# A change to a kernel

A Trainium2 kernel in Tile for eight cores. Each change is traced through the code before it is run; then its result is given, and at the end why.

## The inputs

From the reference program:

~~~python
kernel_name = 'mk_prb_d2_jaxref_r8_97765e'
~~~

The reference program's inputs, by name, type and shape, before any split over the cores:

~~~text
L0_attn_x: bfloat16 [4, 1024, 128]
L0_attn_wq: bfloat16 [128, 128]
L0_attn_aq: bfloat16 [16, 128]
L0_attn_bq: bfloat16 [128, 16]
L0_attn_wk: bfloat16 [128, 128]
L0_attn_ak: bfloat16 [16, 128]
L0_attn_bk: bfloat16 [128, 16]
L0_attn_wv: bfloat16 [128, 128]
L0_attn_av: bfloat16 [16, 128]
L0_attn_bv: bfloat16 [128, 16]
L0_attn_wo: bfloat16 [128, 128]
L0_attn_ao: bfloat16 [16, 128]
L0_attn_bo: bfloat16 [128, 16]
L0_ffn_Wr: bfloat16 [128, 8]
L0_ffn_W1: bfloat16 [8, 128, 512]
L0_ffn_W2: bfloat16 [8, 512, 128]
L0_ffn_W3: bfloat16 [8, 128, 512]
L1_attn_W: bfloat16 [768, 128]
L1_attn_b: bfloat16 [768]
L1_attn_Wd: bfloat16 [128, 256]
L1_ffn_gate_w: bfloat16 [128, 8]
L1_ffn_gate_b: bfloat16 [8]
L1_ffn_w1: bfloat16 [8, 128, 512]
L1_ffn_b1: bfloat16 [8, 512]
L1_ffn_w2: bfloat16 [8, 512, 128]
L1_ffn_b2: bfloat16 [8, 128]
~~~

## The kernel

This version passes the check below. Parts that the changes do not touch are left out, as marked.

~~~python
import concourse.bass as bass
from concourse import mybir
from concourse.masks import make_identity
AF = mybir.ActivationFunctionType
ALU = mybir.AluOpType
BF = mybir.dt.bfloat16
F32 = mybir.dt.float32
U32 = mybir.dt.uint32
AX = mybir.AxisListType
ET = mybir.EngineType
GROUPS = [
    [(0, 0, 512)],
# ... lines 13 to 19 left out
def kernel(tc, ins, outs):
    nc = tc.nc
    V, S, G, T = nc.vector, nc.scalar, nc.gpsimd, nc.tensor
    with tc.sbuf_pool(name="cst", bufs=1) as cst, tc.sbuf_pool(name="wk", bufs=2) as wk:
        _body(tc, nc, V, S, G, T, cst, wk, ins, outs)
def _body(tc, nc, V, S, G, T, cst, wk, ins, outs):
    ins = {k: v[tuple(slice(None) for _ in v.shape)] for k, v in ins.items()}
    def sb(name, shape, dt=F32):
        return cst.tile(list(shape), dt, name=name)
    ld = nc.sync.dma_start
# ... lines 30 to 34 left out
    W1 = sb("W1", [128, 8, 512], BF)
    W3 = sb("W3", [128, 8, 512], BF)
    W2 = sb("W2", [128, 8, 4, 128], BF)
    U1 = sb("U1", [128, 8, 512], BF)
    U2 = sb("U2", [128, 8, 4, 128], BF)
    x_src = ins["L0_attn_x"].rearrange("b (m h q c) d -> (b h) m q (c d)", h=2, q=16, c=4)
    for h in range(2):
        [nc.scalar, nc.sync][h].dma_start(out=x_all[:, 4 * h:4 * h + 4, :].rearrange("p c d -> p (c d)"), in_=x_src[h])
    def ld_w(i):
        n = "kqvo"[i]
# ... lines 45 to 61 stand in the diff
    wd = sb("wd", [128, 256], BF)
    ld(out=wd[:], in_=ins["L1_attn_Wd"])
    gb_b = sb("gb_b", [128, 8], BF)
    ld(out=gb_b[:], in_=ins["L1_ffn_gate_b"].unsqueeze(0).partition_broadcast(128).rearrange("p o e -> p (o e)"))
    b2_b = sb("b2_b", [16, 128], BF)
    for k in range(2):
        ld(out=b2_b[8 * k:8 * k + 8], in_=ins["L1_ffn_b2"])
    bg_b = sb("bg_b", [128, 6], BF)
# ... lines 70 to 76 stand in the diff
    make_identity(nc, id_f[:])
    id_b = sb("id_b", [128, 128], BF)
    G.tensor_copy(id_b[:], id_f[:])
    msk2 = sb("msk2", [128, 2, 64], BF)
    G.memset(msk2[:], 1.0)
    G.affine_select(out=msk2[:], in_=msk2[:], pattern=[[64, 2], [1, 64]], compare_op=ALU.is_ge, fill=0.0, base=0, channel_multiplier=-1)
# ... lines 83 to 87 left out
    kmask = sb("kmask", [128, 4])
    msk = sb("msk", [128, 1, 64], BF)
# ... lines 90 to 93 left out
        V.tensor_scalar(out=rs, in0=mv, scalar1=1e-5, scalar2=None, op0=ALU.add)
        S.activation(rs, rs, AF.Ln)
        S.activation(rs, rs, AF.Exp, scale=-0.5)
    def ln_apply(eng, out, x, m, r):
        eng.tensor_scalar(out=out, in0=x, scalar1=m, scalar2=r, op0=ALU.subtract, op1=ALU.mult)
    def router(lg, x32, wr, name, bias=None, eps=False, use_tanh=False):
        l = sb(name + "l", [128, 4, 8])
        if bias is None:
            V.tensor_copy(l[:], lg[:])
        else:
            V.tensor_tensor(out=l[:], in0=lg[:], in1=bias.unsqueeze(1).broadcast_to([128, 4, 8]), op=ALU.add)
        mx = sb(name + "mx", [128, 4, 8])
        ix = sb(name + "ix", [128, 4, 8], U32)
        for c in range(4):
            V.max(out=mx[:, c, :], in_=l[:, c, :])
        ex = sb(name + "ex", [128, 4, 8])
        V.tensor_tensor(out=ex[:], in0=mx[:], in1=mx[:, :, 0:1].broadcast_to([128, 4, 8]), op=ALU.subtract)
        for c in range(4):
            V.max_index(out=ix[:, c, :], in_max=mx[:, c, :], in_values=l[:, c, :])
        ixf = sb(name + "ixf", [128, 4, 2])
        V.tensor_copy(ixf[:], ix[:, :, 0:2])
        cb = sb(name + "cb", [128, 4, 8])
        cb2 = sb(name + "cb2", [128, 4, 8])
        io = iota8[:].unsqueeze(1).broadcast_to([128, 4, 8])
        for k, t in ((0, cb), (1, cb2)):
            V.tensor_tensor(out=t[:], in0=io, in1=ixf[:, :, k:k + 1].broadcast_to([128, 4, 8]), op=ALU.is_equal)
        yield
        if use_tanh:
            S.activation(ex[:], ex[:], AF.Tanh, scale=0.5)
        else:
            S.activation(ex[:], ex[:], AF.Exp)
        yield
        if use_tanh:
            om = sb(name + "om", [128, 4, 8])
            V.tensor_scalar(out=om[:], in0=ex[:], scalar1=-1.0, scalar2=1.0, op0=ALU.mult, op1=ALU.add)
            V.reciprocal(om[:], om[:])
            V.scalar_tensor_tensor(out=ex[:], in0=ex[:], scalar=1.0, in1=om[:], op0=ALU.add, op1=ALU.mult)
        den = sb(name + "den", [128, 4, 1])
        V.tensor_tensor(out=den[:], in0=ex[:, :, 0:1], in1=ex[:, :, 1:2], op=ALU.add)
        if eps:
            sm = sb(name + "sm", [128, 4, 1])
            V.reduce_sum(out=sm[:], in_=ex[:], axis=AX.X)
            V.scalar_tensor_tensor(out=den[:], in0=sm[:], scalar=1e-9, in1=den[:], op0=ALU.mult, op1=ALU.add)
        V.reciprocal(den[:], den[:])
        w = sb(name + "w", [128, 4, 2])
        V.tensor_tensor(out=w[:], in0=ex[:, :, 0:2], in1=den[:].broadcast_to([128, 4, 2]), op=ALU.mult)
        for k, t in ((0, cb), (1, cb2)):
            V.tensor_tensor(out=t[:], in0=t[:], in1=w[:, :, k:k + 1].broadcast_to([128, 4, 8]), op=ALU.mult)
        V.tensor_tensor(out=cb[:], in0=cb[:], in1=cb2[:], op=ALU.add)
        yield cb
    cbd = nc.dram_tensor("cbd", [8, 512], F32)
    with tc.manual_schedule(engines={ET.Activation, ET.PE, ET.DVE, ET.Pool, ET.SP}):
# ... lines 146 to 148 left out
        V.reduce_sum(out=kmask[:], in_=id_f[:].rearrange("p (i j d) -> p j i d", j=4, d=8), axis=AX.XY)
# ... lines 150 to 154 left out
        G.memset(perm[:], 0.0)
        for k in range(2):
            G.tensor_copy(perm[:, k, :].rearrange("p (i jj r) -> p i jj r", jj=2, r=16)[:, :, :, 0:8], id_b[:].rearrange("p (i k jj d) -> p k i jj d", k=2, jj=2, d=8)[:, k])
        V.reduce_sum(out=den01[:, 0:1], in_=id_f[:].rearrange("p (a t r) -> p t a r", t=2, r=8)[:, 1], axis=AX.XY)
        V.tensor_scalar(out=den01[:, 1:2], in0=den01[:, 0:1], scalar1=-1.0, scalar2=1.0, op0=ALU.mult, op1=ALU.add)
        for t in range(2):
            G.tensor_copy(dperm[:].rearrange("p (a t r) -> p t a r", t=2, r=8)[:, t], id_f[:].rearrange("p (a t r) -> p t a r", t=2, r=8)[:, 1])
# ... lines 162 to 172 stand in the diff
            def warm(n):
                for _ in range(n):
                    T.matmul(wmt[0][:, 0:128], lhsT=id_b[:], rhs=id_b[:], start=True, stop=True)
# ... lines 176 to 178 left out
            def fold_a(lo, hi, ev):
                bt = bank("bt", (16, 4, 128), BF)
                fold_t.append(bt)
                for i in range(lo, hi):
                    T.transpose(bt[:, i, :], b4[:, i, :], id_b[:])
                ev(bT[:, lo:hi], bt[:, lo:hi])
            def fold_b(lo, hi, ev):
                wt = bank("wt", (128, 4, 128))
                for i in range(lo, hi):
                    T.matmul(wt[:, i, :], lhsT=w4[:, i, :], rhs=id_b[:], start=True, stop=False)
                    T.matmul(wt[:, i, :], lhsT=a4[:, i, :], rhs=bT[:, i, :], start=False, stop=True)
                ev(WT[:, lo:hi], wt[:, lo:hi])
            def s_16th(o, i):
                S.activation(o, i, AF.Copy, scale=1.0 / 16)
            def v_16th(o, i):
# ... lines 194 to 202 left out
            for h in range(2):
                lo, hi = 4 * h, 4 * h + 4
# ... lines 205 to 208 left out
                ln_rs(mva[:, lo:hi, 1:2], rsa[:, lo:hi])
                if h == 0:
                    s_16th(bT[:, 0:2], fold_t[0][:, 0:2])
            V.scalar_tensor_tensor(out=nmr[:, 0:2], in0=mva[:, 0:2, 0:1], scalar=-1.0, in1=rsa[:, 0:2], op0=ALU.mult, op1=ALU.mult)
            for c in range(2):
                S.activation(xna[:, c, :], x_all[:, c, :], AF.Identity, bias=nmr[:, c, :], scale=rsa[:, c, :])
# ... lines 215 to 221 stand in the diff
                pta = bank("pta", (128, 4, 128), BF)
                for c in range(4):
                    T.transpose(pta[:, c, :], xna[:, 4 * h + c, :], id_b[:])
                V.tensor_copy(xaT[:, h, :].rearrange("d (p c) -> d c p", c=4), pta[:])
                warm(3)
            xo16 = sb("xo16", [128, 512], BF)
            KT = sb("KT", [128, 1024], BF)
            KTm = sb("KTm", [128, 4, 1024], BF)
            def kview(t, h):
                return t.rearrange("d (m h r) -> d m h r", h=2, r=64)[:, :, h, :]
            pks = []
            for h in range(2):
# ... lines 234 to 339 stand in the diff
            xn = sb("xn", [128, 4, 128])
            xo32 = sb("xo32", [128, 4, 128])
            wr = sb("wr", [128, 2, 8])
            WgT = sb("WgT", [128, 6, 128], BF)
            WdT = sb("WdT", [128, 2, 128], BF)
            Wo = sb("Wo", [128, 2, 128], BF)
            y_sb = sb("y_sb", [128, 4, 128])
            cns, st8 = [], {}
            def own():
                V.tensor_copy(x_own[:], x_all[:, bass.ds(4 * h_v, 4), :])
                V.tensor_copy(mvo[:], mva[:, bass.ds(4 * h_v, 4), 0:1])
                V.tensor_copy(rso[:], rsa[:, bass.ds(4 * h_v, 4), :])
# ... lines 352 to 359 stand in the diff
                    T.transpose(pt[:, c, :], xn[:, c, :], id_f[:])
                V.tensor_copy(xo32[:], pt[:])
            def values(n):
                pv = bank("pv", (128, 4, 128))
                for k in range(4):
                    kb = 4 * n + k
                    for h in range(2):
                        T.matmul(pv[64 * h:64 * h + 64, k, :], lhsT=xaT[:, h, 64 * kb:64 * kb + 64], rhs=WT[:, 2, :], start=True, stop=True)
                pvr = pv[:].rearrange("p k (i j d) -> p k i j d", j=4, d=8)
                for j in range(4):
                    o = 16 * (j % 2)
                    V.tensor_copy(vaug[:, 4 * n:4 * n + 4, j, :, o:o + 8], pvr[:, :, :, j, :])
            def ktm(j):
                V.tensor_scalar(out=KTm[:, j, :], in0=KT[:], scalar1=kmask[:, j:j + 1], scalar2=None, op0=ALU.mult)
            def logits0(lo, hi):
                if lo == 0:
                    st8["lg"] = bank("lgt", (128, 4, 8))
# ... lines 377 to 383 stand in the diff
                    ld(out=U1[:, e:e + 4], in_=ins["L1_ffn_w1"][e:e + 4].rearrange("e d f -> d e f"))
                    ld(out=U2[:, e:e + 4], in_=ins["L1_ffn_w2"][e:e + 4].rearrange("e (p b) d -> p e b d", b=4))
            def router_act():
                next(st8["r"])
            def router_end():
                st8["cb"] = next(st8["r"])
            def combine_bcast():
                cbT_p = bank("cbT_p", (8, 4, 128))
# ... lines 392 to 400 stand in the diff
                for k in range(6):
                    T.transpose(wgp[:, k, :], wg[:, k, :], id_b[:])
                V.tensor_copy(WgT[:], wgp[:])
            def l1_wd():
                wdp = bank("wdp", (128, 2, 128), BF)
                for k in range(2):
                    T.transpose(wdp[:, k, :], wd[:, 128 * k:128 * k + 128], id_b[:])
                V.tensor_scalar(out=WdT[:], in0=wdp[:], scalar1=0.5, scalar2=None, op0=ALU.mult)
            def out_weights():
# ... lines 410 to 413 left out
            def norm_a(k):
                dt_ = bank("dt_", (128, 4, 8))
                for c in range(4):
                    T.matmul(dt_[:, c, :], lhsT=cds[k][:, c::4], rhs=id_f[:, 8::16], start=True, stop=True)
                rd = wk.tile([128, 4, 8], F32, name="rd", tag="rd")
                V.reciprocal(rd[:], dt_[:])
                st8["rd%d" % k] = dt_
                rdx = wk.tile([128, 4, 8, 16], F32, name="rdx", tag="f32", bufs=3)
                V.tensor_copy(rdx[:], rd[:].unsqueeze(3).broadcast_to([128, 4, 8, 16]))
                st8["rdx%d" % k] = rdx
# ... lines 424 to 428 left out
            def check_a():
# ... lines 430 to 439 left out
            def check_c():
                st8["n_ok"] = nc.values_load(nok[:], min_val=0, max_val=8192)
            lnd, rbs, cnl = {}, {}, {}
            def last_ln(h):
                lnd[h] = wk.tile([128, 2, 128], F32, name="lnd", tag="f32", bufs=3)
                S.activation(lnd[h][:], cur["ctx"][:].rearrange("k (p c) -> k c p", c=4)[:, 2 * h:2 * h + 2], AF.Ln, scale=den01[:, 0:1], bias=den01[:, 1:2])
            def last_perm(h):
# ... lines 447 to 457 stand in the diff
                V.tensor_tensor(out=cnl[h][:], in0=cur["ctx"][:].rearrange("k (p c) -> k c p", c=4)[:, 2 * h:2 * h + 2], in1=rbs[h][:], op=ALU.mult)
            def norm_rb(k):
                st8["rb"] = rb = bank("rb")
                for c in range(4):
                    T.matmul(rb[:, 128 * c:128 * c + 128], lhsT=st8["rdx%d" % k][:, c].rearrange("p a r -> p (a r)"), rhs=id_f[:], start=True, stop=True)
            def norm_b(k):
                norm_rb(k)
                rb = st8["rb"]
                cn = sb("cn%d" % len(cns), [128, 4, 128], BF)
                V.tensor_tensor(out=cn[:], in0=cds[k][:].rearrange("k (p c) -> k c p", c=4), in1=rb[:].rearrange("k (c p) -> k c p", c=4), op=ALU.mult)
                cns.append(cn)
            def l1_consts():
                G.tensor_scalar(out=bgh[:], in0=bg_b[:], scalar1=0.5, scalar2=None, op0=ALU.mult)
                G.tensor_scalar(out=bgp[:], in0=bg_b[:], scalar1=0.5, scalar2=None, op0=ALU.add)
                G.tensor_copy(gbf[:], gb_b[:])
                G.tensor_copy(b1f[:], b1_b[:])
                G.memset(C[:], 1.0)
                G.memset(lnb[:], -11.512925464970229)
            lnb = sb("lnb", [128, 1])
            bgh = sb("bgh", [128, 6])
# ... lines 478 to 496 stand in the diff
                qt = sb("qt", [128, 4])
                V.tensor_copy(qt[:].unsqueeze(1), qt2[:, one(h_v, 1), :])
                kt = pt_([128, 1024], "kt")
# ... lines 500 to 506 stand in the diff
                mx = sb("mx", [128, 4, 4, 4])
# ... lines 508 to 515 stand in the diff
                    V.tensor_copy(Kc[:].unsqueeze(1), KTm[:, one(j, 1), :])
                    V.tensor_scalar(out=ma[:], in0=kt[:], scalar1=qt[:, one(qc, 1)], scalar2=-1e30, op0=ALU.is_gt, op1=ALU.mult)
                    for i in range(4):
                        for n in range(2):
                            sq = bank("sq")
                            T.matmul(sq[:], lhsT=Qc[32 * i:32 * i + 32, :], rhs=Kc[32 * i:32 * i + 32, 512 * n:512 * n + 512], start=True, stop=True)
                            V.tensor_tensor(out=ss[:, 512 * n:512 * n + 512], in0=sq[:], in1=ma[:, 512 * n:512 * n + 512], op=ALU.add)
                        V.reduce_max(out=mxf[:, one(qj, 1), i:i + 1], in_=ss[:].unsqueeze(1), axis=AX.X)
                pcs = sb("pcs", [128, 3, 4, 4, 4], BF)
                for t in range(3):
# ... lines 526 to 545 stand in the diff
                    for t in range(3):
                        V.tensor_copy(Z[:].rearrange("q c (i g d) -> q c g i d", g=4, d=8)[:, :, one(jn, 1), :, t], pcs[:, t, :, one(j, 1), :])
                    pz_ = bank("pz_")
                    for c in range(4):
                        T.matmul(pz_[:, 128 * c:128 * c + 128], lhsT=Z[:, c, :], rhs=id_b[:], start=True, stop=True)
                    V.scalar_tensor_tensor(out=q2[:], in0=QT[:], scalar=keep[:, one(jn, 1)], in1=pz_[:], op0=ALU.mult, op1=ALU.add)
                    V.tensor_scalar(out=k2[:].unsqueeze(1), in0=KTm[:, one(j, 1), :], scalar1=kmask[:, one(jn, 1)], scalar2=None, op0=ALU.add)
                    ctx = bankc("ectx")
                    T.matmul(ctx[:], lhsT=zz[:], rhs=QT[:], start=True, stop=False, skip_group_check=True)
                    with tc.For_i(0, 8) as kb:
# ... lines 556 to 558 left out
                        for i in range(4):
                            sc = bank("esc")
                            T.matmul(sc[:], lhsT=kk[32 * i:32 * i + 32, :], rhs=q2[32 * i:32 * i + 32, :], start=True, stop=True)
                            V.tensor_scalar(out=se[:], in0=sc[:], scalar1=0.0, scalar2=None, op0=ALU.min)
                            S.activation(P[:, i, :], se[:], AF.Exp, scale=1.0 / 8.0 ** 0.5)
                        V.tensor_tensor(out=P[:], in0=P[:], in1=mk[:].broadcast_to([128, 4, 512]), op=ALU.mult)
                        for i in range(4):
                            T.matmul(ctx[32 * i:32 * i + 32, :], lhsT=vv[:, i, :], rhs=P[:, i, :], start=False, stop=False, skip_group_check=True)
                    V.tensor_tensor(out=ecd[:, one(j // 2, 1), :], in0=ecd[:, one(j // 2, 1), :], in1=ctx[:].unsqueeze(1), op=ALU.add)
                for k in range(2):
# ... lines 569 to 672 stand in the diff
                V.tensor_scalar(out=rs1[:], in0=mv1[:, :, 1:2], scalar1=1e-5, scalar2=None, op0=ALU.add)
            def ln2_rs():
                S.activation(rs1[:], rs1[:], AF.Ln)
                S.activation(rs1[:], rs1[:], AF.Exp, scale=-0.5)
            def ln2_stats():
                for h in range(2):
                    ln2_copy(h)
# ... lines 680 to 707 stand in the diff
            tail_proj(1, 1, cnl[1], True)
            check_b()
            for h in range(2):
# ... lines 711 to 726 stand in the diff
            xp16 = sb("xp16", [128, 4, 128], BF)
            xp32 = sb("xp32", [128, 4, 128])
            V.tensor_copy(xp16[:, 0:2], pt1[0][:])
            S.copy(xp16[:, 2:4], pt1[1][:])
            for k in range(2):
                V.tensor_copy(xp32[:, 2 * k:2 * k + 2], pt1[k][:])
            xpl = xp16[:].rearrange("d c p -> d p c")
            xpc = xp16[:].rearrange("d c p -> d (c p)")
# ... lines 735 to 746 stand in the diff
                e, f = divmod(b, 4)
                if f == 0:
                    ys[e] = bank2("y", (128, 4, 128))
                y = ys[e]
                ac = accs.pop(b)
# ... lines 752 to 755 left out
            def l1_comb(e):
                y = ys[e]
                for c in range(4):
                    V.scalar_tensor_tensor(out=(ob if e == 7 else x1)[:, c, :], in0=y[:, c, :], scalar=l1["cb"][:, c, e:e + 1], in1=x1[:, c, :], op0=ALU.mult, op1=ALU.add)
            Ft = sb("Ft", [128, 2, 512])
            Ut = sb("Ut", [128, 2, 512])
            gts = [(g, k) for k in (2, 0, 1) for g in range(2)]
# ... lines 763 to 780 stand in the diff
                if k == 1:
                    V.scalar_tensor_tensor(out=Ut[:, g, :], in0=t[:], scalar=1.0, in1=sgs[g][:], op0=ALU.add, op1=ALU.mult)
# ... lines 783 to 793 left out
            def logits1(lo, hi):
                if lo == 0:
                    l1["lg"] = bank2("lg1", (128, 4, 8))
                for c in range(lo, hi):
                    T.matmul(l1["lg"][:, c, :], lhsT=xp32[:, c, :], rhs=wr[:, 1, :], start=True, stop=True)
            def route_a():
                l1["r"] = router(l1["lg"], xp32, wr[:, 1, :], "r1", bias=gbf[:], eps=True, use_tanh=True)
                next(l1["r"])
            def route_b():
                next(l1["r"])
# ... lines 804 to 810 stand in the diff
                while w:
                    o = pt_[:, :, :, 0:w] if w > 1 else ex[:, 1].unsqueeze(3)
                    G.tensor_tensor(out=o, in0=pt_[:, :, :, 0:w], in1=pt_[:, :, :, w:2 * w], op=ALU.mult)
                    w //= 2
            def scan(out, g):
                V.tensor_tensor_scan(out=out[:, g, :], data0=Ft[:, g, :], data1=Ut[:, g, :], initial=0.0, op0=ALU.mult, op1=ALU.add)
# ... lines 817 to 852 left out
            for n in range(6):
# ... lines 854 to 862 left out
                warm(4)
            route_b()
# ... lines 865 to 871 stand in the diff
                18: [lambda: scan(hb, 1)],
# ... lines 873 to 879 stand in the diff
                        (recv,) = cc.sems
                        cc.remote_dma_broadcast_einops(exg[:], ex[:].rearrange("p a g m -> p (a g m)"), remote_sem=recv, repeat="R p f -> S p R f")
# ... lines 882 to 890 left out
            with tc.collective(replica_groups=[list(range(8))], shared_outs=[og[:]], sems=1) as cc:
                (recv,) = cc.sems
                cc.remote_dma_broadcast_einops(og[:], ob[:].rearrange("p c d -> p (c d)"), remote_sem=recv, repeat="R p f -> S p R f")
# ... lines 894 to 898 left out
~~~

## The check

Each version is built for the chip and then run in the instruction-level simulator with its race detector on. The run must end, and the outputs must be finite and agree with the reference within bounds. A version can fail by a data race, a semaphore race, a deadlock, NaN or inf, wrong values, a read of memory that it has not written, or a refusal by the build. The simulator fills memory that was never written with NaN and refuses most reads of bytes that still belong to an earlier tile. Tile gives a tile its slot at its first write; tiles of one tag take their slots in the order in which the code first writes them, while other ready work may be reordered; a deadlock over slots is found when the kernel is built.

## Change 1, to the kernel above

~~~diff
--- before.py
+++ after.py
@@ -45,17 +45,18 @@
         ld(out=w4[:, i, :], in_=ins["L0_attn_w" + n])
         ld(out=b4[:, i, :], in_=ins["L0_attn_b" + n])
         ld(out=a4[:, i, :], in_=ins["L0_attn_a" + n])
-    def ld_w13(e, n):
-        ld(out=W1[:, e:e + n], in_=ins["L0_ffn_W1"][e:e + n].rearrange("e d f -> d e f"))
-        ld(out=W3[:, e:e + n], in_=ins["L0_ffn_W3"][e:e + n].rearrange("e d f -> d e f"))
+    def ld_e(W, n, lo, hi):
+        ld(out=W[:, lo:hi], in_=ins["L0_ffn_" + n][lo:hi].rearrange("e d f -> d e f"))
     ld_w(0)
     ld_w(1)
+    ld_e(W1, "W1", 0, 2)
     ld_w(2)
     ld(out=wr_b[:, 0, :], in_=ins["L0_ffn_Wr"])
-    ld_w13(0, 2)
+    ld_e(W1, "W1", 2, 4)
+    ld_e(W1, "W1", 4, 8)
     ld_w(3)
+    ld_e(W3, "W3", 0, 4)
     ld(out=W2[:, 0:4], in_=ins["L0_ffn_W2"][0:4].rearrange("e (p b) d -> p e b d", b=4))
-    ld_w13(2, 2)
     ld(out=wr_b[:, 1, :], in_=ins["L1_ffn_gate_w"])
     wg = sb("wg", [128, 6, 128], BF)
     ld(out=wg[:], in_=ins["L1_attn_W"].rearrange("(k p) d -> p k d", p=128))
@@ -70,7 +71,7 @@
     ld(out=bg_b[:], in_=ins["L1_attn_b"].rearrange("(k p) -> p k", p=128))
     b1_b = sb("b1_b", [128, 8, 4], BF)
     ld(out=b1_b[:], in_=ins["L1_ffn_b1"].rearrange("e (p b) -> p e b", b=4))
-    ld_w13(4, 4)
+    ld_e(W3, "W3", 4, 8)
     ld(out=W2[:, 4:8], in_=ins["L0_ffn_W2"][4:8].rearrange("e (p b) d -> p e b d", b=4))
     vaug = sb("vaug", [128, 8, 4, 4, 32], BF)
     id_f = sb("id_f", [128, 128])
@@ -162,11 +163,17 @@
         S.preload_act_table_set("natural_log_exp_and_others")
         with tc.psum_pool(name="ps", bufs=1) as ps:
             def bank(name, shape=(128, 512), dt=F32):
-                return ps.tile(list(shape), dt, name=name, tag="hg", bufs=3)
+                return ps.tile(list(shape), dt, name=name, tag="hg", bufs=2)
             p4 = tc.psum_pool(name="p4", bufs=1)
             p4t = p4.__enter__()
             def bank2(name, shape=(128, 512), dt=F32):
                 return p1t.tile(list(shape), dt, name=name, tag="y", bufs=4)
+            def banky(name, shape=(128, 512), dt=F32):
+                return ps.tile(list(shape), dt, name=name, tag="yy")
+            grot = [0]
+            def bankg(name):
+                grot[0] += 1
+                return (banky if grot[0] % 3 == 0 else bank)(name)
             def bankc(name, shape=(128, 512), dt=F32):
                 return ps.tile(list(shape), dt, name=name, tag="cy")
             wmt = [bankc("wm")]
@@ -215,7 +222,7 @@
             warm(3)
             fold_b(0, 2, S.copy)
             warm(14)
-            S.preload_act_table_set("exp_and_others")
+            S.preload_act_table_set("silu_and_others")
             for c in range(2, 8):
                 ln_apply(V, xna[:, c, :], x_all[:, c, :], mva[:, c, 0:1], rsa[:, c, :])
             for h in range(2):
@@ -234,106 +241,88 @@
                 pk = bank("pk")
                 T.matmul(pk[:], lhsT=WT[:, 0, :], rhs=xaT[:, h, :], start=True, stop=True)
                 pks.append(pk[:].rearrange("d (m r) -> d m r", r=64))
-            pq = bank("pq")
+            pq = banky("pq")
             T.matmul(pq[:].unsqueeze(1), lhsT=WT[:, 1, :], rhs=xaT[:, bass.ds(h_t, 1), :], start=True, stop=True)
             QT = sb("QT", [128, 512], BF)
-            V.tensor_scalar(out=kview(KTm[:, 0, :], 0), in0=pks[0], scalar1=kmask[:, 0:1], scalar2=None, op0=ALU.mult)
-            S.activation(kview(KTm[:, 0, :], 1), pks[1], AF.Copy, scale=kmask[:, 0:1])
-            V.tensor_copy(QT[:], pq[:])
-            V.tensor_copy(kview(KT[:], 0), pks[0])
-            V.tensor_copy(kview(KT[:], 1), pks[1])
             V.tensor_copy(xo16[:].unsqueeze(1), xaT[:, bass.ds(h_v, 1), :])
             xoc16 = sb("xoc16", [128, 4, 128], BF)
+            V.tensor_copy(xoc16[:], xo16[:].rearrange("d (p c) -> d c p", c=4))
             xoc = xoc16[:].rearrange("d c p -> d (c p)")
-            warm(6)
             steps = [(j, gi) for j in range(4) for gi in range(5)]
             NS = len(steps)
             sct, Pt, cur = {}, {}, {}
-            def score(s):
+            def bank_s(name):
+                return p4t.tile([128, 2, 512], F32, name=name, tag="sc", bufs=2)
+            def score(s, h):
                 j, gi = steps[s]
-                sc = p4t.tile([128, 4, 512], F32, name="scr", tag="sc")
+                sc = bank_s("scr")
                 for kb, off, n in GROUPS[gi]:
-                    for i in range(4):
-                        T.matmul(sc[:, i, off:off + n], lhsT=KTm[32 * i:32 * i + 32, j, 128 * kb:128 * kb + 128], rhs=QT[32 * i:32 * i + 32, 512 - n:512], start=True, stop=True)
-                sct[s] = sc
-            def expo(s):
+                    for k in range(2):
+                        i = 2 * h + k
+                        T.matmul(sc[:, k, off:off + n], lhsT=KTm[32 * i:32 * i + 32, j, 128 * kb:128 * kb + 128], rhs=QT[32 * i:32 * i + 32, 512 - n:512], start=True, stop=True)
+                sct[(s, h)] = sc
+            def expo(s, h):
                 j, gi = steps[s]
-                P = Pt[(j, gi)] = wk.tile([128, 4, 512], BF, name="P", tag="P", bufs=6)
+                if h == 0:
+                    Pt[(j, gi)] = wk.tile([128, 4, 512], BF, name="P", tag="P", bufs=5)
+                P = Pt[(j, gi)]
                 wid = GROUPS[gi][-1][1] + GROUPS[gi][-1][2]
-                S.activation(P[:, :, 0:wid], sct.pop(s)[:, :, 0:wid], AF.Exp, bias=-25.0, scale=1.0 / 8.0 ** 0.5)
-                eng = V if s == NS - 1 else G
-                for kb, off, n in GROUPS[gi]:
-                    eng.tensor_tensor(out=P[:, :, off:off + 64], in0=P[:, :, off:off + 64], in1=msk[:].broadcast_to([128, 4, 64]), op=ALU.mult)
-            cds = []
+                S.activation(P[:, 2 * h:2 * h + 2, 0:wid], sct.pop((s, h))[:, :, 0:wid], AF.Exp, bias=-25.0, scale=1.0 / 8.0 ** 0.5)
+                if h:
+                    eng = V if s == NS - 1 else G
+                    for kb, off, n in GROUPS[gi]:
+                        eng.tensor_tensor(out=P[:, :, off:off + 64], in0=P[:, :, off:off + 64], in1=msk[:].broadcast_to([128, 4, 64]), op=ALU.mult)
+            cds = [sb("cd%d" % k, [128, 512]) for k in range(2)]
             def pv_group(q):
                 j, gi = divmod(q, 5)
                 P = Pt.pop((j, gi))
-                first, last = gi == 0 and j != 1, gi == 4 and j != 0
+                first, last = gi == 0 and j % 2 == 0, gi == 4 and j % 2 == 1
                 if first:
                     cur["ctx"] = bankc("ctx")
                 ctx = cur["ctx"]
-                if first and j == 3:
-                    T.matmul(ctx[:], lhsT=id_f[:], rhs=cds[1][:], start=True, stop=False, skip_group_check=True)
-                    first = False
                 for kb, off, n in GROUPS[gi]:
                     for i in range(4):
                         T.matmul(ctx[32 * i:32 * i + 32, 512 - n:512], lhsT=vaug[:, kb, j, i, :], rhs=P[:, i, off:off + n], start=first, stop=last, skip_group_check=True)
-                if last and j < 3:
-                    cd = sb("cd%d" % (j // 2), [128, 512])
-                    V.tensor_copy(cd[:], ctx[:])
-                    cds.append(cd)
+                if last and j == 1:
+                    V.tensor_copy(cds[0][:], ctx[:])
             hts, acs, xcs, cBs = {}, {}, {}, {}
             def xc_load(e):
-                cBs[e] = wk.tile([128, 512], F32, name="cB", tag="cB", bufs=4)
+                cBs[e] = wk.tile([128, 512], F32, name="cB", tag="cB", bufs=2)
                 nc.sync.dma_start(out=cBs[e][:], in_=cbd[e:e + 1, :].partition_broadcast(128).rearrange("p o l -> p (o l)"))
             def xc(e):
                 xcs[e] = sb("xc%d" % e, [128, 512], BF)
                 G.tensor_tensor(out=xcs[e][:], in0=xo32[:].rearrange("d c p -> d (c p)"), in1=cBs.pop(e)[:], op=ALU.mult)
-                if e + 4 < 8:
-                    xc_load(e + 4)
-            def ffn_ph(b):
-                e, f = divmod(b, 4)
-                ph = bank("ph")
-                T.matmul(ph[:], lhsT=W1[:, e, f::4], rhs=xoc, start=True, stop=True)
-                hts[b] = ph
-            def ffn_t(b):
-                t = wk.tile([128, 512], F32, name="t", tag="f32", bufs=3)
-                S.activation(t[:], hts[b][:], AF.Tanh, scale=0.5)
-                hts[b] = (t, hts[b])
-            def ffn_u(b):
-                t, ph = hts[b]
-                u = wk.tile([128, 512], F32, name="u", tag="uu", bufs=8)
-                V.scalar_tensor_tensor(out=u[:], in0=t[:], scalar=1.0, in1=ph[:], op0=ALU.add, op1=ALU.mult)
-                hts[b] = u
+                if e + 2 < 8:
+                    xc_load(e + 2)
+            def ffn_h(p):
+                ph = bank_s("ph")
+                for k in range(2):
+                    e, f = divmod(2 * p + k, 4)
+                    T.matmul(ph[:, k, :], lhsT=W1[:, e, f::4], rhs=xoc, start=True, stop=True)
+                hts[p] = ph
+            def ffn_silu(p):
+                t = wk.tile([128, 2, 512], BF, name="si", tag="si", bufs=16)
+                S.activation(t[:], hts[p][:], AF.Silu)
+                hts[p] = t
             def ffn_pg(b):
                 e, f = divmod(b, 4)
                 pg = bank("pg")
                 T.matmul(pg[:], lhsT=W3[:, e, f::4], rhs=xcs[e][:], start=True, stop=True)
-                ac = wk.tile([128, 512], BF, name="ac", tag="ac", bufs=18)
-                V.tensor_tensor(out=ac[:], in0=hts.pop(b)[:], in1=pg[:], op=ALU.mult)
+                ac = wk.tile([128, 512], BF, name="ac", tag="ac", bufs=7)
+                V.tensor_tensor(out=ac[:], in0=hts[b // 2][:, b % 2, :], in1=pg[:], op=ALU.mult)
                 acs[b] = ac
-            def ffn_y(b, y, first):
+            yl = []
+            def ffn_x():
+                yl.append(banky("yl", (128, 4, 128)))
+                T.matmul(yl[0][:].rearrange("p c d -> p (c d)"), lhsT=id_b[:], rhs=x_own[:].rearrange("p c d -> p (c d)"), start=True, stop=False, skip_group_check=True)
+            def ffn_y(b):
                 e, f = divmod(b, 4)
                 ac = acs.pop(b)
                 for c in range(4):
-                    T.matmul(y[:, c, :], lhsT=ac[:, 128 * c:128 * c + 128], rhs=W2[:, e, f, :], start=first and c == 0, stop=False, skip_group_check=True)
-            yl = []
-            yhl = sb("yhl", [128, 2, 512], BF)
-            def tail_split():
-                ysf = y_sb[:].rearrange("p c d -> p (c d)")
-                G.tensor_copy(yhl[:, 0, :], ysf)
-                G.tensor_tensor(out=yhl[:, 1, :], in0=ysf, in1=yhl[:, 0, :], op=ALU.subtract)
-            def tail_start():
-                for h in range(2):
-                    for k in range(2):
-                        T.matmul(yl[h][:].rearrange("p c d -> p (c d)"), lhsT=id_b[:], rhs=yhl[:, k, 256 * h:256 * h + 256], start=k == 0, stop=False, skip_group_check=True)
-            def tail_y(b):
-                e, f = divmod(b, 4)
-                for c in range(4):
-                    T.matmul(yl[c // 2][:, c % 2, :], lhsT=acs[b][:, 128 * c:128 * c + 128], rhs=W2[:, e, f, :], start=False, stop=False, skip_group_check=True)
+                    T.matmul(yl[0][:, c, :], lhsT=ac[:, 128 * c:128 * c + 128], rhs=W2[:, e, f, :], start=False, stop=False, skip_group_check=True)
             def tail_proj(h, k, cn, last):
                 for c in range(2):
-                    T.matmul(yl[h][:, c, :], lhsT=cn[:, c, :], rhs=Wo[:, k, :], start=False, stop=last and c == 1, skip_group_check=True)
+                    T.matmul(yl[0][:, 2 * h + c, :], lhsT=cn[:, c, :], rhs=Wo[:, k, :], start=False, stop=last and h == 1 and c == 1, skip_group_check=True)
             x_own = sb("x_own", [128, 4, 128], BF)
             mvo = sb("mvo", [128, 4, 1])
             rso = sb("rso", [128, 4, 1])
@@ -352,8 +341,6 @@
                 V.tensor_copy(wr[:], wr_b[:])
                 for c in range(4):
                     ln_apply(V, xn[:, c, :], x_own[:, c, :], mvo[:, c, :], rso[:, c, :])
-            def own2():
-                V.tensor_copy(xoc16[:], xo16[:].rearrange("d (p c) -> d c p", c=4))
             def own_T():
                 pt = bank("pt", (128, 4, 128))
                 for c in range(4):
@@ -377,7 +364,7 @@
                 for c in range(lo, hi):
                     T.matmul(st8["lg"][:, c, :], lhsT=xo32[:, c, :], rhs=wr[:, 0, :], start=True, stop=True)
                 if hi == 4:
-                    st8["r"] = router(st8["lg"], xo32, wr[:, 0, :], "r0")
+                    st8["r"] = router(st8["lg"], xo32, wr[:, 0, :], "r0", use_tanh=True)
                     next(st8["r"])
             def load_u():
                 for e in range(0, 8, 4):
@@ -392,9 +379,9 @@
                 for c in range(4):
                     T.transpose(cbT_p[:, c, :], st8["cb"][:, c, :], id_f[:])
                 cbT0 = sb("cbT0", [8, 4, 128])
-                V.tensor_scalar(out=cbT0[:], in0=cbT_p[:], scalar1=0.5, scalar2=None, op0=ALU.mult)
+                V.tensor_copy(cbT0[:], cbT_p[:])
                 nc.sync.dma_start(out=cbd[:, :], in_=cbT0[:].rearrange("e c p -> e (c p)"))
-                for e in range(4):
+                for e in range(2):
                     xc_load(e)
             def l1_wg():
                 wgp = bank("wgp", (128, 6, 128), BF)
@@ -447,11 +434,11 @@
                 rbs[h] = bank2("rbp", (128, 256))
                 T.matmul(rbs[h][:], lhsT=dperm[:], rhs=lnd[h][:].rearrange("k c p -> k (c p)"), start=True, stop=True)
             def last_exp(h):
-                r = wk.tile([128, 2, 128], F32, name="rbe", tag="uu", bufs=8)
+                r = wk.tile([128, 2, 128], F32, name="rbe", tag="uu", bufs=4)
                 S.activation(r[:].rearrange("k c p -> k (c p)"), rbs[h][:], AF.Exp, scale=-1.0, accum_out=big[:, h:h + 1])
                 rbs[h] = r
             def last_chk(h):
-                j = wk.tile([128, 2, 128], F32, name="chk", tag="cB", bufs=4)
+                j = wk.tile([128, 2, 128], F32, name="chk", tag="cB", bufs=2)
                 S.activation(j[:], lnd[h][:], AF.Exp, bias=lnb[:], accum_out=big[:, 2 + h:3 + h])
             def last_cn(h):
                 cnl[h] = sb("cnl%d" % h, [128, 2, 128], BF)
@@ -478,19 +465,10 @@
             bgp = sb("bgp", [128, 6])
             gbf = sb("gbf", [128, 8])
             b1f = sb("b1f", [128, 8, 4])
-            fill = {
-                2: [combine_bcast, lambda: fold_b(3, 4, V.tensor_copy), lambda: values(0), lambda: values(1), lambda: ktm(1)],
-                3: [lambda: ktm(2)],
-                4: [out_weights],
-                8: [load_u, lambda: ktm(3)],
-                10: [l1_consts],
-                14: [lambda: norm_a(0), check_a],
-                15: [lambda: norm_b(0)],
-            }
             def exact_attention():
                 one = bass.ds
                 def pt_(shape, name):
-                    return wk.tile(list(shape), F32, name=name, tag="P", bufs=6)
+                    return wk.tile(list(shape), F32, name=name, tag="P", bufs=5)
                 qt2 = sb("qt2", [128, 2, 4])
                 G.iota(qt2[:], pattern=[[64, 2], [256, 4]], base=0, channel_multiplier=1, allow_small_or_imprecise_dtypes=True)
                 G.tensor_scalar(out=qt2[64:128], in0=qt2[64:128], scalar1=64.0, scalar2=None, op0=ALU.add)
@@ -500,7 +478,7 @@
                 G.iota(kt[:], pattern=[[1, 1024]], base=0, channel_multiplier=0, allow_small_or_imprecise_dtypes=True)
                 qk2 = pt_([128, 2, 512], "qk2")
                 G.iota(qk2[:], pattern=[[64, 2], [128, 8], [1, 64]], base=0, channel_multiplier=-1, allow_small_or_imprecise_dtypes=True)
-                qk = wk.tile([128, 512], F32, name="qk", tag="cB", bufs=4)
+                qk = wk.tile([128, 512], F32, name="qk", tag="cB", bufs=2)
                 V.tensor_copy(qk[:].unsqueeze(1), qk2[:, one(h_v, 1), :])
                 kb128 = sb("kb128", [128, 8])
                 V.tensor_scalar(out=kb128[:], in0=iota8[:], scalar1=128.0, scalar2=None, op0=ALU.mult)
@@ -508,8 +486,8 @@
                 mxf = mx[:].rearrange("q c j i -> q (c j) i")
                 ma = pt_([128, 1024], "ma")
                 ss = pt_([128, 1024], "ss")
-                Qc = wk.tile([128, 128], BF, name="Qc", tag="ac", bufs=18)
-                Kc = wk.tile([128, 1024], BF, name="Kc", tag="uu", bufs=8)
+                Qc = wk.tile([128, 128], BF, name="Qc", tag="ac", bufs=7)
+                Kc = wk.tile([128, 1024], BF, name="Kc", tag="uu", bufs=4)
                 with tc.For_i(0, 16) as qj:
                     qc, j = qj // 4, qj % 4
                     V.tensor_copy(Qc[:], QT[:, one(qc * 128, 128)])
@@ -526,20 +504,20 @@
                     V.tensor_scalar(out=pcs[:, t], in0=mx[:], scalar1=-1.0, scalar2=None, op0=ALU.mult)
                     if t < 2:
                         V.tensor_tensor(out=mx[:], in0=mx[:], in1=pcs[:, t], op=ALU.add)
-                zz = wk.tile([128, 128], BF, name="zz", tag="ac", bufs=18)
+                zz = wk.tile([128, 128], BF, name="zz", tag="ac", bufs=7)
                 V.memset(zz[:], 0.0)
-                Z = wk.tile([128, 4, 128], BF, name="Z", tag="ac", bufs=18)
-                q2 = wk.tile([128, 512], BF, name="q2", tag="ac", bufs=18)
-                k2 = wk.tile([128, 1024], BF, name="k2", tag="uu", bufs=8)
+                Z = wk.tile([128, 4, 128], BF, name="Z", tag="ac", bufs=7)
+                q2 = wk.tile([128, 512], BF, name="q2", tag="ac", bufs=7)
+                k2 = wk.tile([128, 1024], BF, name="k2", tag="uu", bufs=4)
                 ecd = pt_([128, 2, 512], "ecd")
                 V.memset(ecd[:], 0.0)
-                kk = wk.tile([128, 128], BF, name="kk", tag="ac", bufs=18)
-                vv = wk.tile([128, 4, 32], BF, name="vv", tag="ac", bufs=18)
+                kk = wk.tile([128, 128], BF, name="kk", tag="ac", bufs=7)
+                vv = wk.tile([128, 4, 32], BF, name="vv", tag="ac", bufs=7)
                 keep = sb("keep", [128, 4])
                 V.tensor_scalar(out=keep[:], in0=kmask[:], scalar1=-1.0, scalar2=1.0, op0=ALU.mult, op1=ALU.add)
-                P = wk.tile([128, 4, 512], BF, name="P", tag="P", bufs=6)
+                P = wk.tile([128, 4, 512], BF, name="P", tag="P", bufs=5)
                 se = wk.tile([128, 512], F32, name="se", tag="f32", bufs=3)
-                mk = wk.tile([128, 1, 512], BF, name="mk", tag="ac", bufs=18)
+                mk = wk.tile([128, 1, 512], BF, name="mk", tag="ac", bufs=7)
                 with tc.For_i(0, 4) as j:
                     jn = (j + 1) % 4
                     V.memset(Z[:], 0.0)
@@ -569,104 +547,96 @@
                     V.tensor_copy(cds[k][:], ecd[:, k, :])
                     norm_a(k)
                     norm_b(k)
-                tail_start()
-                for b in range(first_y, 32):
-                    tail_y(b)
+                yo = bank("yo", (128, 4, 128))
                 for k in range(2):
-                    for h in range(2):
-                        tail_proj(h, k, cns[1 + k][:, 2 * h:2 * h + 2, :], k == 1)
+                    for c in range(4):
+                        T.matmul(yo[:, c, :], lhsT=cns[1 + k][:, c, :], rhs=Wo[:, k, :], start=k == 0 and c == 0, stop=k == 1 and c == 3, skip_group_check=True)
+                V.tensor_tensor(out=yl[0][:], in0=yo[:], in1=y_sb[:], op=ALU.add)
                 ln2_stats()
-            TN = {s: 2 for s in range(3, 19)}
-            PG = {s: 2 for s in range(5, 20)}
-            PV = {4: [0, 1], 5: [2, 3], 6: [4, 5], 13: [10, 11], 14: [12, 13], 15: [14], 19: [15, 16, 17, 18]}
-            PV.update({q + 1: [q] for q in range(6, 10)})
-            WIN = ((11, 12, 3), (16, 17, 3))
-            XC = {s: s - 4 for s in range(4, 12)}
-            nb, ng, ny, win = 0, 0, 0, None
+            ng, ny = 0, 0
             def pg(n):
                 nonlocal ng
                 for _ in range(n):
-                    if ng < nu:
+                    if ng < 32:
                         ffn_pg(ng)
                         ng += 1
-            def window(s, half):
-                nonlocal win, first_y, ny
-                for n, (lo, hi, k) in enumerate(WIN):
-                    if s == lo and half == 0:
-                        win = bankc("yw", (128, 4, 128))
-                        first_y = ny
-                    if lo <= s <= hi:
-                        for _ in range(k):
-                            if ny < ng:
-                                ffn_y(ny, win, ny == first_y)
-                                ny += 1
-                    if s == hi and half == 1:
-                        V.tensor_tensor(out=y_sb[:], in0=y_sb[:] if n else x_own[:], in1=win[:], op=ALU.add)
-                if s == NS - 1 and half == 0:
-                    tail_split()
-            first_y = 0
-            score(0)
-            own()
-            fold_a(2, 3, v_16th)
-            nu = 0
+            def ys_(n, lag=1):
+                nonlocal ny
+                for _ in range(n):
+                    if ny < ng - lag:
+                        ffn_y(ny)
+                        ny += 1
+            def keys():
+                V.tensor_copy(QT[:], pq[:])
+                V.tensor_copy(kview(KT[:], 0), pks[0])
+                V.tensor_copy(kview(KT[:], 1), pks[1])
+            def v_copy(o, i):
+                V.tensor_copy(o, i)
+            fill0 = {
+                1: [keys, lambda: fold_a(2, 3, v_16th)],
+                2: [own, ffn_x],
+                3: [lambda: fold_b(2, 3, v_copy)],
+                4: [own_T],
+                6: [lambda: logits0(0, 4)],
+                7: [lambda: values(0), router_act],
+                8: [router_end, combine_bcast],
+                9: [lambda: values(1)],
+                10: [lambda: ktm(0)],
+                11: [lambda: fold_a(3, 4, v_16th), lambda: ktm(1)],
+                12: [lambda: fold_b(3, 4, v_copy), l1_wg],
+                13: [out_weights, l1_wd, lambda: ktm(2)],
+                14: [l1_consts, lambda: ktm(3), lambda: xc(0)],
+                15: [lambda: xc(1), load_u],
+            }
+            ffn_h(0)
+            ffn_h(1)
+            for p in range(16):
+                ffn_silu(p)
+                if p + 2 < 16:
+                    ffn_h(p + 2)
+                else:
+                    score(0, p - 14)
+                for f in fill0.get(p, []):
+                    f()
+            S.preload_act_table_set("exp_and_others")
+            fill1 = {
+                13: [lambda: norm_a(0), check_a],
+                14: [lambda: norm_b(0)],
+            }
+            XC = {0: 2, 2: 3, 4: 4, 6: 5, 8: 6, 10: 7}
             for s in range(NS):
-                if s == 2:
-                    router_act()
-                expo(s)
-                if s < 2:
-                    warm(12)
-                    if s:
-                        logits0(0, 4)
-                    score(s + 1)
-                    if s == 0:
-                        fold_b(2, 3, V.tensor_copy)
-                        own_T()
-                    else:
-                        own2()
-                    continue
-                if s == 2:
-                    router_end()
-                    fold_a(3, 4, v_16th)
-                    l1_wg()
-                    l1_wd()
-                tn, gn = TN.get(s, 0), PG.get(s, 0)
-                pg(1 if gn else 0)
-                if tn:
-                    ffn_ph(nb)
-                for q in PV.get(s, []):
-                    pv_group(q)
-                if tn > 1:
-                    ffn_ph(nb + 1)
+                expo(s, 0)
+                if s + 1 < NS:
+                    score(s + 1, 0)
+                pg(1)
+                if s > 1:
+                    pv_group(s - 2)
+                expo(s, 1)
+                if s + 1 < NS:
+                    score(s + 1, 1)
+                pg(1)
+                ys_(2)
                 if s in XC:
                     xc(XC[s])
-                window(s, 0)
-                for i in range(tn):
-                    ffn_t(nb + i)
-                if s + 1 < NS:
-                    score(s + 1)
-                for i in range(tn):
-                    ffn_u(nb + i)
-                for f in fill.get(s, []):
+                for f in fill1.get(s, []):
                     f()
-                pg(gn - 1)
-                window(s, 1)
-                nb += tn
-                nu = nb
+                if s == NS - 2:
+                    ys_(32, 0)
+                    V.tensor_copy(y_sb[:], yl[0][:])
+            pv_group(18)
             p4.__exit__(None, None, None)
             p1 = tc.psum_pool(name="p1", bufs=1)
             p1t = p1.__enter__()
-            first_y = ny
             x1 = sb("x1", [128, 4, 128])
             st1 = sb("st1", [128, 4, 6])
             mv1 = sb("mv1", [128, 4, 2])
             rs1 = sb("rs1", [128, 4, 1])
             xn1 = sb("xn1", [128, 4, 128])
-            yl += [bank2("yl", (128, 2, 128)) for _ in range(2)]
             def ln2_copy(h):
-                S.copy(x1[:, 2 * h:2 * h + 2, :], yl[h][:])
+                S.copy(x1[:, 2 * h:2 * h + 2, :], yl[0][:, 2 * h:2 * h + 2, :])
             def ln2_bn(h):
                 for c in range(2):
-                    V.bn_stats(out=st1[:, 2 * h + c, :], in_=yl[h][:, c, :])
+                    V.bn_stats(out=st1[:, 2 * h + c, :], in_=yl[0][:, 2 * h + c, :])
             def ln2_var():
                 for c in range(4):
                     V.bn_aggr(out=mv1[:, c, :], in_=st1[:, c, :])
@@ -680,28 +650,19 @@
                     ln2_bn(h)
                 ln2_var()
                 ln2_rs()
-            def ys_(k):
-                nonlocal ny
-                for _ in range(k):
-                    if ny < ng:
-                        tail_y(ny)
-                        ny += 1
             S.preload_act_table_set("natural_log_exp_and_others")
             pv_group(19)
             last_ln(0)
             last_ln(1)
             last_chk(0)
-            tail_start()
-            pg(1)
+            for h in range(2):
+                tail_proj(h, 0, cns[0][:, 2 * h:2 * h + 2, :], False)
             last_perm(0)
-            pg(1)
             last_perm(1)
             last_exp(0)
             last_exp(1)
             last_chk(1)
-            for h in range(2):
-                tail_proj(h, 0, cns[0][:, 2 * h:2 * h + 2, :], False)
-            ys_(32)
+            warm(8)
             last_cn(0)
             tail_proj(0, 1, cnl[0], True)
             last_cn(1)
@@ -711,16 +672,18 @@
                 ln2_bn(h)
                 ln2_copy(h)
             ln2_var()
+            wmt[0] = bankc("wm1")
+            warm(16)
             check_c()
             ln2_rs()
-            with tc.If(st8["n_ok"] < 4736):
+            with tc.If(st8["n_ok"] < 4608):
                 exact_attention()
             S.preload_act_table_set("gelu_and_others")
-            wmt[0] = bankc("wm1")
-            warm(44)
+            wmt[0] = bankc("wm2")
+            warm(14)
             pt1 = [bank("pt1", (128, 2, 128)) for _ in range(2)]
             for c in range(4):
-                ln_apply(G if c // 2 else V, xn1[:, c, :], (x1[:, c, :] if c // 2 else yl[0][:, c, :]), mv1[:, c, 0:1], rs1[:, c, :])
+                ln_apply(G if c == 3 else V, xn1[:, c, :], (x1[:, c, :] if c == 3 else yl[0][:, c, :]), mv1[:, c, 0:1], rs1[:, c, :])
             for c in range(4):
                 T.transpose(pt1[c // 2][:, c % 2, :], xn1[:, c, :], id_f[:])
             warm(6)
@@ -735,12 +698,12 @@
             phs, accs, ys = {}, {}, {}
             def l1_ph(b):
                 e, f = divmod(b, 4)
-                ph = bank("ph")
+                ph = bankg("ph")
                 T.matmul(ph[:], lhsT=U1[:, e, f::4], rhs=xpc, start=True, stop=True)
                 phs[b] = ph
             def l1_act(b):
                 e, f = divmod(b, 4)
-                ac = wk.tile([128, 512], BF, name="ac", tag="ac", bufs=18)
+                ac = wk.tile([128, 512], BF, name="ac", tag="ac", bufs=7)
                 S.activation(ac[:], phs.pop(b)[:], AF.Gelu, bias=b1f[:, e, f:f + 1])
                 accs[b] = ac
             def l1_y(b):
@@ -763,18 +726,18 @@
             zt, sgs = {}, {}
             def gate_mm(n):
                 g, k = gts[n]
-                z = bank("z")
+                z = bankg("z")
                 T.matmul(z[:], lhsT=WgT[:, 2 * k + g, :], rhs=xpl, start=True, stop=True)
                 zt[n] = z
             def gate_act(n):
                 g, k = gts[n]
-                t = wk.tile([128, 512], F32, name="t", tag="uu" if k == 1 else "f32", bufs=8 if k == 1 else 3)
+                t = wk.tile([128, 512], F32, name="t", tag="uu" if k == 1 else "f32", bufs=4 if k == 1 else 3)
                 S.activation(t[:], zt[n][:], AF.Tanh, bias=bgh[:, 2 * k + g:2 * k + g + 1], scale=0.5)
                 zt[n] = (zt[n], t)
                 if k == 0:
                     G.tensor_scalar(out=Ft[:, g, :], in0=t[:], scalar1=0.5, scalar2=0.5, op0=ALU.mult, op1=ALU.add)
                 if k == 2:
-                    sg = wk.tile([128, 512], F32, name="sg", tag="uu", bufs=8)
+                    sg = wk.tile([128, 512], F32, name="sg", tag="cB", bufs=2)
                     G.tensor_scalar(out=sg[:], in0=t[:], scalar1=0.5, scalar2=0.5, op0=ALU.mult, op1=ALU.add)
                     V.scalar_tensor_tensor(out=sg[:], in0=zt[n][0][:], scalar=bgp[:, 4 + g:5 + g], in1=sg[:], op0=ALU.add, op1=ALU.max)
                     sgs[g] = sg
@@ -804,7 +767,7 @@
                 l1["cb"] = next(l1["r"])
             def prods():
                 G.tensor_copy(Fs[:], Ft[:, :, 0::64])
-                pt_ = wk.tile([128, 2, 8, 32], F32, name="prd", tag="uu", bufs=8)
+                pt_ = wk.tile([128, 2, 8, 32], F32, name="prd", tag="uu", bufs=4)
                 G.tensor_tensor(out=pt_[:], in0=Fr[:, :, :, 0:32], in1=Fr[:, :, :, 32:64], op=ALU.mult)
                 G.memset(Ft[:, :, 0::64], 0.0)
                 w = 16
@@ -865,7 +828,7 @@
             local(0)
             comb_T()
             local(1)
-            fill1 = {
+            fill2 = {
                 7: [comb_T2, lambda: l1_comb(0)],
                 15: [carries],
                 16: [lambda: scan(hb, 0)],
@@ -873,7 +836,7 @@
             }
             for b in range(32):
                 l1_act(b)
-                for f in fill1.get(b, []):
+                for f in fill2.get(b, []):
                     f()
                 if b == 1:
                     with tc.collective(replica_groups=[list(range(8))], shared_outs=[exg[:]], sems=1) as cc:
~~~

### Trace

1. The diff in order.
 - Loads: `ld_w13` becomes `ld_e`, touching W1 and W3.
 - PSUM: tag `hg` goes from 3 slots to 2, and `banky` adds tag `yy`. `bankg` alternates between them. `bankc` (tag `cy`) and `wmt` stay.
 - Activation table: `silu_and_others` replaces `exp_and_others` there.
 - Score and FFN: `bank_s` has tag `sc`, two slots of [128,2,512]. New `si` has 16 slots. P drops to 5 slots, ac to 7, uu to 4 and cB to 2.
 - `yl` becomes one `yy` tile opened by `ffn_x`. `own2` goes, and the router uses tanh.
 - Combine loses its 0.5 factor and preloads two cB tiles.
 - Exact path: smaller pools, and a new `yo`.
 - Schedule: an FFN loop over p of 16, then NS=20 steps.
 - Tail: `warm(8)`, `wm1` with `warm(16)`, then `wm2` with `warm(14)`. The threshold becomes 4608.
 - L1: `bankg`, `sg` on cB, and the rename to `fill2`.

2. Loads. W1 is covered by 0:2, 2:4 and 4:8. W3 is covered by 0:4 and 4:8. W2's two halves stay. All experts have a writer under the right name before `ffn_h` and `ffn_pg`.

3. PSUM space. `hg` takes 2 banks, `yy` 1 and `cy` 1. `sc` takes 2 slots × 2 banks = 4. The sum is 8 banks of 2 KiB. After `p4.__exit__`, `y` with 4 slots takes the place of `sc`, again 8. The space fits exactly.

4. Can `hg` or `yy` stall at the start? `pks` holds both `hg` slots and `pq` holds `yy`. At p=0 `fill0` has no entry. At p=1 `keys` reads `pq`, `pks[0]` and `pks[1]`, and `fold_a(2, 3, v_16th)` asks for `bt` only after it. At p=2 `own` precedes `ffn_x`, which takes `yy` after `pq` is finished. Later fills evacuate each bank as they go. This closes on the order inside the lists.

5. The `sc` rotation. `ffn_h(0)` and `ffn_h(1)` fill both slots. `ffn_silu(0)` frees one for `ffn_h(2)`. At p=14 and 15 `score(0, 0)` and `score(0, 1)` follow silu 14 and 15. In the main loop `expo(s, 0)` precedes `score(s + 1, 0)`, and likewise for half 1. The rotation closes.

6. FFN data. `si` has 16 slots for p=0..15, so none is reused. `xc(0)` and `xc(1)` run at p=14 and 15. `pg` reaches e=2 at s=4, while xc(2) is written at s=0. The last is e=7 at s=14, with xc(7) at s=10. cB's two slots close because `xc(e)` pops before `xc_load(e + 2)`. For ac, at s=0 ng=2 and ny=1. Two enter and two leave per step afterwards, within 7 slots. The exact path uses Qc, zz, Z, q2, kk, vv and mk, seven in all.

7. `yl` accumulation. `ffn_x` uses start=True over all 512 columns, and every later matmul uses start=False. The Trainium skill's page on PSUM says that `first_mm` clears the bits of the bank and that later writes add where a bit is set, so the sum holds. In `yo`, only k=0, c=0 starts, so the other columns find clear bits and overwrite, which is also right. The add of `yo` and `y_sb` has one PSUM input, which is legal.

8. Operands of `ffn_x`: `lhsT=id_b[:]` is BF. `rhs=x_own[:]` comes from `sb("x_own", [128, 4, 128], BF)`, so it is BF too. Other matmuls with printed dtypes pair like with like, and the removed `tail_split` made bf16 halves before multiplying by `id_b`. So this is not a mixed pair, and no risk of a refusal comes from it.

9. SBUF. `si` adds 16 × 2048 = 32768 bytes. P gives back 4096, ac 11264, uu 8192, cB 4096 and `yhl` 2048, together 29696. Growth is 3072 bytes plus `r0om`'s 128. The total cannot be formed from the printed lines.

10. PV order. `pv_group(s - 2)` runs from s=2. q=0 opens ctx with `first`, and q=9 at s=11 closes it and copies to `cds[0]`. q=10 at s=12 opens the second ctx, after that copy. `norm_a(0)` at s=13 reads `cds[0]` after its write. P holds three or four live tiles of 5.

11. Now `cy`, one slot. Its printed users in code order are `wm` (`wmt = [bankc("wm")]`), ctx at q=0, ctx at q=10, `wm1`, possibly `ectx`, then `wm2`. `warm` writes `wmt[0]`. Which tile does the new `warm(8)` write? It stands after `last_chk(1)` and before `last_cn(0)`. The first printed reassignment, `wmt[0] = bankc("wm1")`, comes after `ln2_var()`. So `warm(8)` writes the original `wm`.

12. Does that matter? A tile's release depends on all its accessors, so `wm` is held until the matmuls of `warm(8)`. The ctx of `pv_group(0)`, at s=2, needs the only `cy` slot at its first write. Under `tc.manual_schedule`, which lists ET.PE, the ctx matmuls precede `warm(8)` on the PE. Even without that order, `warm(8)` cannot help: same-tag first writes keep code order, and PE must pass ctx to reach it. ctx waits for `wm`'s release, and that release waits for an instruction behind ctx.

13. Could an earlier rule save it? Before the change the next `warm` after ctx was `warm(44)`, directly after `wmt[0] = bankc("wm1")`, so `wm` ended before the first `pv_group`. Reassigning from `cy` before `warm(8)` would make PE wait there, since `last_cn` still reads `cur["ctx"]`. The left-out bodies of `check_a` and similar are unseen, but no printed line moves `wmt[0]`.

14. Remaining tail. `wm1` follows both `last_cn` reads of ctx, `ectx` comes after `warm(16)`, and `wm2` comes after the If. `bankg`'s `yy` turn comes after `yl`'s last reads in `ln_apply`. These close.

15. Weighing. The cycle on the single `cy` slot, between `wm` with its late `warm(8)` and the first ctx, holds on every schedule and should be found when the kernel is built. The forecast is a deadlock.

Verdict before the run: it deadlocks (chance of passing: 7 in 100).

### Result

The version deadlocked.

~~~text
concourse.bass_interp.DeadlockException: Deadlock detected!
Tile ctx_640 (needed by I-641, InstMatmult from kernel.py::285) is waiting for a slot of tag 'cy' of pool 'ps' (bufs=1); all of that tag's slots are held by wm_197.
Tile cB_740 (needed by I-741, InstDMACopy from kernel.py::291) is waiting for a slot of tag 'cB' (without tag= or offset=, a tile's tag is its name) of pool 'wk' (bufs=2); all of that tag's slots are held by cB_596, cB_667.
If the tiles on a line above must be live at the same time, raise bufs= for their tag or give some of them another tag.
Core 0, ins I-642, InstMatmult from kernel.py::285 deadlocked waiting for instruction I-641, InstMatmult from kernel.py::285 to start in instruction I-642
Core 0, ins I-643, InstMatmult from kernel.py::285 deadlocked waiting for instruction I-641, InstMatmult from kernel.py::285 to start in instruction I-643
Core 0, ins I-649, InstMatmult from kernel.py::262 deadlocked waiting for instruction I-644, InstMatmult from kernel.py::285 to start in instruction I-649
Core 0, ins I-650, InstMatmult from kernel.py::262 deadlocked waiting for instruction I-649, InstMatmult from kernel.py::262 to start in instruction I-650
Core 0, ins I-651, InstMatmult from kernel.py::262 deadlocked waiting for instruction I-649, InstMatmult from kernel.py::262 to start in instruction I-651
Core 0, ins I-651, InstMatmult from kernel.py::262 deadlocked waiting for instruction I-650, InstMatmult from kernels/tile_own_f
~~~

## Trying a fix

Steps 11 and 12 found it: `wm_197` holds tag `cy` for the added `warm(8)`, so `ctx_640` cannot start at I-641. The `cB_740` line, held by `cB_596` and `cB_667`, likely follows from that stall. `warm(8)` can take a bank outside `cy`; tag `y` has one.

~~~diff
--- before.py
+++ after.py
@@ -663,4 +663,5 @@
             last_exp(1)
             last_chk(1)
+            wmt[0] = bank2("wm0")
             warm(8)
             last_cn(0)
~~~

`wm` now ends before the first `pv_group`, so `ctx` gets `cy`. Tag `y` has 4 slots; the two `rbp` tiles and `wm0` use 3, and `wm0` ends at `warm(8)`, so PSUM stays at 8 banks. A remaining risk is `hg` at 2 slots in left-out lines, which the first deadlock could hide. A pass is somewhat more likely than not. Chance of passing: 66 in 100.

The patched version passed the check.

The pass confirms that releasing `wm` before the first `ctx` closes the fault. It does not settle which instruction kept the second message line waiting; the patched version was not run on a chip. The patch cures the fault for the check and keeps `warm(8)`, at the price of one otherwise unused slot of tag `y` there. Deleting `warm(8)` would also end the hold, but gives up a part of the change.

## Why change 1 failed

The rule that decides the case is that Tile releases a tile only after all its accessors, while tiles of one tag share its slots. An engine that runs its instructions in order cannot reach the holder's last accessor past one that waits for the slot. In the passing kernel `wmt[0] = bankc("wm1")` stood directly before the first printed `warm` after the `ctx` tiles, so `wm` was finished by then.

On a chip. The build stops while the instructions are being ordered, so no program exists and nothing reaches a chip.

The trace in hindsight. Steps 11 and 12 decided it, and they hold as far as the order on the PE goes.

Step 4 stands: `fill0` has no key 0, and `keys` is first in the list at key 1. Step 6's count of seven `ac` tiles on the exact path also recounts right. Step 12 overreaches from "Even without that order": `warm(8)` is not the first write of a tile, so the rule on first writes does not place it, and only the order on the PE puts it behind `ctx`. Step 15's "holds on every schedule" does not need that claim: here `tc.manual_schedule` lists ET.PE, so the order on the PE is the same on every schedule.

Step 9's unformed SBUF total is settled for the check: the patched version passes with it unchanged. Step 13 left unseen bodies such as `check_a` open; the message shows that none of them had freed the slot.

To carry over. When a change adds a call that writes through a rebindable handle such as `wmt[0]`, find which tile the handle names at that point. Its slot stays taken until that call, so check that the tag's other slots are enough for the later tiles that must be written before it; a one-slot tag has none.
